# A change to a kernel

A Trainium2 kernel in raw Bass. Each change is traced through the code before it is run; then its result is given, and at the end why.

## The inputs

The reference program's inputs, by name, type and shape:

~~~text
L0_attn_x: float32 [16, 256, 128]
L0_attn_Wq: float32 [128, 128]
L0_attn_bq: float32 [128]
L0_attn_Wk: float32 [128, 32]
L0_attn_bk: float32 [32]
L0_attn_Wv: float32 [128, 32]
L0_attn_bv: float32 [32]
L0_attn_Wo: float32 [128, 128]
L0_attn_bo: float32 [128]
L0_ffn_gate_w: float32 [8, 128]
L0_ffn_experts_gate_up: float32 [8, 352, 128]
L0_ffn_experts_down: float32 [8, 128, 176]
L0_ffn_shared_gate_w: float32 [352, 128]
L0_ffn_shared_up_w: float32 [352, 128]
L0_ffn_shared_down_w: float32 [128, 352]
L0_ffn_shared_expert_gate_w: float32 [1, 128]
L1_attn_W_DQ: float32 [128, 32]
L1_attn_b_DQ: float32 [32]
L1_attn_W_UQ: float32 [32, 1024]
L1_attn_b_UQ: float32 [1024]
L1_attn_W_DKV: float32 [128, 32]
L1_attn_b_DKV: float32 [32]
L1_attn_W_UK: float32 [32, 1024]
L1_attn_b_UK: float32 [1024]
L1_attn_W_UV: float32 [32, 1024]
L1_attn_b_UV: float32 [1024]
L1_attn_W_QR: float32 [32, 256]
L1_attn_b_QR: float32 [256]
L1_attn_W_KR: float32 [128, 32]
L1_attn_b_KR: float32 [32]
L1_attn_W_O: float32 [1024, 128]
L1_attn_b_O: float32 [128]
L1_ffn_W1: float32 [128, 32]
L1_ffn_b1: float32 [32]
L1_ffn_W2: float32 [32, 8]
L1_ffn_b2: float32 [8]
L1_ffn_Wa: float32 [8, 128, 512]
L1_ffn_Wb: float32 [8, 512, 128]
~~~

## The kernel

This version passes the check below. Parts that the changes do not touch are left out, as marked.

~~~python
from collections import namedtuple
from contextlib import ExitStack
import numpy as np
import concourse.bass as bass
from concourse import mybir
F32 = mybir.dt.float32
F32R = mybir.dt.float32r
I32 = mybir.dt.int32
ALU = mybir.AluOpType
ACT = mybir.ActivationFunctionType
AX = mybir.AxisListType
P = 128
H = 128
NB, SEQ = 16, 256
NT = NB * SEQ // P
TPB = SEQ // P
TPC = 4
NC = NT // TPC
EPS = 1e-5
E0, I0, SI0, TOP0 = 8, 176, 352, 2
MT0 = -(-(E0 * I0 + SI0) // P)
NG0 = E0 + 1
GC = NG0 + 1
# ... lines 24 to 35 left out
def wait(eng, sem, value, start=0):
    if not (isinstance(value, int) and value <= 0):
        eng.wait_ge(sem, start + value)
# ... lines 39 to 57 left out
def program(nc, a, out, stages):
    ctx = ExitStack()
    with ctx:
        def sb(name, shape, dt=F32):
            return ctx.enter_context(nc.sbuf_tensor(name, shape, dt))
        def sems(prefix, which):
            return names({n: ctx.enter_context(nc.semaphore(f"{prefix}_{n}")) for n in which.split()})
        PS = ctx.enter_context(nc.psum_tensor("PS", [P, 8, 512], F32))
        def bank(k, n=1):
            return PS[:, k:k + n, :].rearrange("p b n -> p (b n)")
        X = sb("X", [P, NT, H])
        xt_at = nc.sbuf_base
        XT = sb("XT", [P, NT * P])
        XHI = sb("XHI", [P, NT * P], F32R)
        XLO = sb("XLO", [P, NT * P], F32R)
        XN = sb("XN", [P, 2, TPC, H])
# ... lines 74 to 78 left out
        WU = [sb(f"WU{i}", [P, MT0 * P], F32R) for i in range(2)]
        WD = [sb(f"WD{i}", [P, MT0, H], F32R) for i in range(2)]
        SEL = sb("SEL", [P, 2 * P], F32R)
# ... lines 82 to 84 left out
        AR = sb("AR", [P, 7936])
# ... lines 86 to 103 left out
        G = sems("all", "x_in0 x_in1 x_in2 x_in3 small_in up_in raw_in split stats_new zeroed table out_done")
        T = {}
        for name, n in SMALL.items():
            T[name] = small(n)
        T = names(T)
# ... lines 109 to 117 left out
        rev, ident, ones = T.rev, T.ident, T.ones
        block = ctx.enter_context(nc.Block())
        def keep_busy(pe, o, count):
            for _ in range(count):
                pe.matmul(o[:, 0:P], ident, ident, start=True, stop=True)
# ... lines 123 to 131 left out
        N = sems("next", "chain ln var rstd nb xn tr xt")
# ... lines 133 to 212 left out
        XTC = XT[:, 0:1024].rearrange("p (u n) -> p u n", u=2)
# ... lines 214 to 237 left out
        SHARED = (E0 * I0) // P
        def w_count(c, m):
            return 2 * c + m // SHARED + 1
        def on_act(n, c):
            return TPC if n == 0 else 0 if c < AHEAD else 2 if c < 4 else 3
# ... lines 243 to 245 left out
        def part_done(n, k):
            sem, count = x_done(n)
            return sem, count if k else count - (NC // 2 if n == 0 else TPC // TPB)
# ... lines 249 to 281 left out
        def x_stats(q):
            v = nc.vector
            v.wait_ge((G.x_in0, G.x_in1, G.x_in2, G.x_in3)[q], 16)
            for c in (2 * q, 2 * q + 1):
                for t in range(TPC):
                    last = v.bn_stats(STAT[:, c * TPC + t, :], X[:, c * TPC + t, :])
                last.then_inc(G.stats_new, 1)
        def normed_dve(n, c):
            S, D = ST[n], counts(n)
            v = nc.vector
            if on_act(n, c) == TPC:
# ... lines 293 to 297 left out
            for t in range(on_act(n, c), TPC):
                k = c * TPC + t
                last = v.tensor_scalar(XN[:, c % 2, t, :], X[:, k, :], RSTD[:, k:k + 1], NBIAS[:, k:k + 1], ALU.mult, ALU.add)
            last.then_inc(S.xn, 1)
        def f0_norm_dve(n):
# ... lines 303 to 309 left out
                stats_in(n, 1)
            else:
                stats_in(n, 1)
# ... lines 313 to 319 stand in the diff
                if n == 0 and c == 0 or n and c == NC - 3:
                    scale_in(n, 1)
                if c + 2 < NC:
                    normed_dve(n, c + 2)
                if c > 0:
                    logits_out(n, c - 1)
                if n == 0 and c == 2:
                    gate_logits(v, n, gates, 0)
                if c == 3:
                    gate_share(v, n, gates, 0)
                if c in (3, 5):
                    gate_best(v, n, gates, 0, c // 5)
                if c in (4, 6):
# ... lines 333 to 366 stand in the diff
                pe.wait_ge(S.xna, D.xna + c + 1 - (AHEAD if n else 0))
            if n and c < 2:
                pe.wait_ge(ST[n - 1].smax, NS0 * NB)
# ... lines 370 to 406 stand in the diff
            return x[:, half(h)].unsqueeze(2).to_broadcast([P, half(h).stop - half(h).start, n])
        def gate_tensors(h):
            ts = half(h)
            if h:
                return PR[:, ts], EQ[:, ts], P2[:, ts]
            return tuple(bank(6)[:, i * 64:(i + 1) * 64].rearrange("p (t e) -> p t e", t=HEAD * TPC) for i in range(3))
        def gate_logits(v, n, ch, h):
            S, ts = ST[n], half(h)
            pr, eq, p2 = gate_tensors(h)
            v.wait_ge(S.lg_dve, counts(n).lg_dve + (NC if h else HEAD))
            ch.link(v.tensor_reduce(T1[:, ts], LG[:, ts, 0:E0], AX.X, ALU.max))
            v.tensor_tensor(pr, LG[:, ts, 0:E0], bh(T1, h, E0), ALU.subtract).then_inc(S.p_max, 1)
        def gate_exps(n, h):
# ... lines 420 to 424 left out
            act.activation(SG[:, ts], LG[:, ts, E0], ACT.Exp, scale=-1.0).then_inc(S.p_exp, 1)
        def gate_share(v, n, ch, h, parts=(0, 1, 2)):
            S, D, ts = ST[n], counts(n), half(h)
            pr, eq, p2 = gate_tensors(h)
            if 0 in parts:
                v.wait_ge(S.p_exp, D.p_exp + 2 * h + 2)
                ch.link(v.tensor_reduce(T1[:, ts], pr, AX.X, ALU.add))
            if 1 in parts:
                ch.link(v.reciprocal(T2[:, ts], T1[:, ts]))
            if 2 in parts:
                ch.link(v.tensor_tensor(pr, pr, bh(T2, h, E0), ALU.mult))
        def gate_best(v, n, ch, h, k, parts=(0, 1, 2)):
            ts = half(h)
            pr, eq, p2 = gate_tensors(h)
            src = p2 if k else pr
            if 0 in parts:
                ch.link(v.tensor_reduce(T1[:, ts], src, AX.X, ALU.max))
            if 1 in parts:
                ch.link(v.tensor_tensor(eq, src, bh(T1, h, E0), ALU.is_equal))
            if 2 in parts:
                ch.link(v.tensor_tensor(eq, eq, rev.unsqueeze(1).to_broadcast([P, ts.stop - ts.start, E0]), ALU.mult))
        def gate_first(v, n, ch, h, k, parts=(0, 1, 2)):
            ts = half(h)
            pr, eq, p2 = gate_tensors(h)
            if 0 in parts:
                ch.link(v.tensor_reduce(T2[:, ts], eq, AX.X, ALU.max))
            if 1 in parts and k == 0:
                ch.link(v.tensor_tensor(OH[:, ts], eq, bh(T2, h, E0), ALU.is_equal))
            if 2 in parts and k == 0:
                ch.link(v.scalar_tensor_tensor(p2.rearrange("p t e -> p (t e)"), OH[:, ts].rearrange("p t e -> p (t e)"),
                                               -2.0, pr.rearrange("p t e -> p (t e)"), ALU.mult, ALU.add))
            if 1 in parts and k:
                ch.link(v.tensor_tensor(eq, eq, bh(T2, h, E0), ALU.is_equal))
            if 2 in parts and k:
                ch.link(v.tensor_tensor(OH[:, ts], eq, OH[:, ts], ALU.add))
        def gate_weights(v, n, ch, h, parts=(0, 1, 2, 3)):
            S, ts = ST[n], half(h)
            pr, eq, p2 = gate_tensors(h)
            if 0 in parts:
                v.tensor_tensor(WALL[:, ts, 0:E0], pr, OH[:, ts], ALU.mult)
            if 1 in parts:
                ch.link(v.tensor_scalar(SG[:, ts], SG[:, ts], 1.0, None, ALU.add))
            if 2 in parts:
                ch.link(v.reciprocal(T1[:, ts], SG[:, ts]))
            if 3 in parts:
                v.tensor_copy(WALL[:, ts, E0:NG0], T1[:, ts].unsqueeze(2)).then_inc(S.w_all, 1)
        def wt_place(r):
            return (bank(7), slice((r + 1) * 512, (r + 2) * 512)) if r else (bank(6, 2), slice(0, 1024))
        def wt_turn(n, r):
            S, D = ST[n], counts(n)
            pe = nc.tensor
            pe.wait_ge(S.w_all, D.w_all + (2 if r else 1))
            o, at = wt_place(r)
            wait(pe, S.wt_lo, r, D.wt_lo)
            if r in (1, 2, 4, 6):
                pe.wait_ge(S.x_new, D.x_new + r // 2 + 1)
            for t in range(at.start // P, at.stop // P):
                last = pe.transpose(o[0:NG0, t * P - at.start:(t + 1) * P - at.start], WALL[:, t, :], ident)
            last.then_inc(S.wt_pe, 1)
        def wt_high(n, r):
            S, D = ST[n], counts(n)
            o, at = wt_place(r)
            nc.scalar.wait_ge(S.wt_pe, D.wt_pe + r + 1)
            nc.scalar.activation(WTS[0:NG0, at], o[0:NG0, :], ACT.Copy).then_inc(S.wt_hi, 1)
        def wt_low(n, r):
            S, D = ST[n], counts(n)
            o, at = wt_place(r)
            nc.vector.wait_ge(S.wt_hi, D.wt_hi + r + 1)
            nc.vector.tensor_tensor(WTS[32:32 + NG0, at], o[0:NG0, :], WTS[0:NG0, at].bitcast(F32),
                                    ALU.subtract).then_inc(S.wt_lo, 1)
        LATE_ROWS = (MT0 + 9, 2 * MT0 + 8, 2 * MT0 + 11, 3 * MT0 + 8, 3 * MT0 + 11, 4 * MT0 + 8)
        def late_pe(n, c, m):
# ... lines 497 to 520 stand in the diff
            if k - 2 in LATE_ROWS:
                wt_low(n, 1 + LATE_ROWS.index(k - 2))
        def f0_norm_pe(n):
            S, D = ST[n], counts(n)
            pe = nc.tensor
            if n:
# ... lines 527 to 536 stand in the diff
        def f0_norm_act(n):
            if n == 0:
# ... lines 539 to 545 stand in the diff
                if n == 0 and c == 0:
                    root_in(n, 1)
                if c + 2 < NC:
                    normed_in(n, c + 2)
        def f0_dve(n):
# ... lines 551 to 553 left out
            def back(c):
                v.wait_ge(S.back, D.back + c + 1)
                xs = X[:, bass.ds(c * TPC, TPC), :]
                v.tensor_tensor(xs, xs, bank(7).rearrange("p (t h) -> p t h", t=TPC), ALU.add).then_inc(S.x_new, 1)
                v.wait_ge(S.x_new, D.x_new + c + 1)
                for t in range(TPC):
                    last = v.bn_stats(STAT[:, c * TPC + t, :], X[:, c * TPC + t, :])
                last.then_inc(S.st_new, 1)
                if ahead(n):
                    v.wait_ge(S.st_new, D.st_new + c + 1)
                    for k in range(c * TPC, (c + 1) * TPC):
                        last = v.bn_aggr(MV[:, k, :], STAT[:, k, :])
                    last.then_inc(N.ln, 1)
            def next_bias(c):
                ts = slice(c * TPC, (c + 1) * TPC)
                v.wait_ge(N.rstd, normed_before(n) + c + 1)
                v.scalar_tensor_tensor(NBIAS[:, ts], MV[:, ts, 0], -1.0, RSTD[:, ts], ALU.mult, ALU.mult).then_inc(N.nb, 1)
            def next_low(c):
                F, E = ST[n + 1], counts(n + 1)
                at = slice(c * 512, (c + 1) * 512)
                v.wait_ge(F.xhi, E.xhi + c + 1)
                v.tensor_tensor(XLO[:, at], bank(7), XHI[:, at].bitcast(F32), ALU.subtract).then_inc(F.xlo, 1)
                v.tensor_reduce(POOL[:, 2 * c:2 * c + 2], bank(7).rearrange("p (b q) -> p b q", b=2), AX.X, ALU.add)\
                    .then_inc(N.xt, 1)
# ... lines 578 to 583 stand in the diff
                    v.wait_ge(S.prod, D.prod + k + 1)
                    if k == 0:
                        wt_low(n, 0)
                    v.wait_ge(S.w_pe, D.w_pe + w_count(c, m))
                    wait(v, S.h_lo, k - 1, D.h_lo)
                    v.tensor_tensor(GAT[:, m % 2, :], PRD[:, m % 2, :], bank(4 + m // SHARED), ALU.mult).then_inc(S.gated, 1)
                    if m == 7 and not first:
                        back(c - 1)
                    if ahead(n) and m == 10 and not first:
# ... lines 593 to 601 left out
            if to_zones(n):
                next_low(NC - 2)
                for e in DVE_LO[0:2]:
# ... lines 605 to 610 stand in the diff
            def chunk(c):
                for m in range(MT0):
                    k = MT0 * c + m
                    g.wait_ge(S.h_hi, D.h_hi + k + 1)
# ... lines 615 to 620 stand in the diff
                        add_out_bias(g, n + 1, c - 2)
                    if to_zones(n) and c == 5 and m in (10, 12):
                        low_part(n + 1, 6, m // 12)
# ... lines 624 to 632 left out
            if ahead(n):
                next_power(g, n, NC - 1, TPC)
        def f0_act(n):
# ... lines 636 to 638 left out
            def high(c, m):
# ... lines 640 to 642 left out
                act.activation(HH[k % 3], GAT[:, m % 2, :], ACT.Copy).then_inc(S.h_hi, 1)
            def acc_copy(c):
                act.wait_ge(S.down, D.down + MT0 * c + MT0)
                wait(act, S.back, c, D.back)
                act.activation(acc(n), bank(6), ACT.Copy, scale=0.5).then_inc(S.acc_copied, 1)
            def next_normed(c, t):
# ... lines 649 to 651 left out
                k = c * TPC + t
                ins = act.activation(normed_rows(n, c)[:, t, :], X[:, k, :], ACT.Identity, scale=RSTD[:, k:k + 1],
                                     bias=NBIAS[:, k:k + 1])
                if t == TPC - 1:
                    ins.then_inc(N.xn, 1)
            def next_copy(c):
                act.wait_ge(N.tr, turned_before(n) + c + 1)
                at = slice(c * 512, (c + 1) * 512)
                if to_zones(n):
                    act.activation(XHI[:, at], bank(7), ACT.Copy).then_inc(ST[n + 1].xhi, 1)
                else:
                    act.activation(XT[:, at], bank(7), ACT.Copy).then_inc(N.xt, 1)
            def chunk(c, first):
                for m in range(MT0):
                    k = MT0 * c + m
                    if ahead(n) and m == 2 and c > 1:
                        next_copy(c - 2)
                    if m == 3 and not first:
                        acc_copy(c - 1)
# ... lines 671 to 676 stand in the diff
                        high_part(n + 1, 7, m // 7)
                    if m == 1 and first:
                        wt_high(n, 0)
# ... lines 680 to 684 left out
                    elif not first:
                        high(c - 1, MT0 - 1)
                    if ahead(n) and m > 10 and not first:
                        next_normed(c - 1, m - 11)
                    if ahead(n) and m == MT0 - 1 and not first:
                        next_normed(c - 1, TPC - 1)
# ... lines 691 to 699 left out
            acc_copy(NC - 1)
            FRONT["act"] = names(dict(next_normed=next_normed, next_copy=next_copy))
        def f0_pe(n):
# ... lines 703 to 709 stand in the diff
                last.then_inc(sem, 1)
            def up(c, m):
                k = MT0 * c + m
                wait(pe, S.silu, k - 1, D.silu)
                product(bank(m % 2), WG, m, c, S.g_pe)
                wait(pe, S.prod, k - 1, D.prod)
                product(bank(2 + m % 2), WU, m, c, S.u_pe)
# ... lines 717 to 723 stand in the diff
            def down(c, m):
# ... lines 725 to 732 stand in the diff
                                     stop=(m == MT0 - 1 and j == 2))
                last.then_inc(S.down, 1)
            def back(c):
                pe.wait_ge(S.acc_copied, D.acc_copied + c + 1)
                wait(pe, S.x_new, c, D.x_new)
                if ahead(n):
                    wait(pe, N.xt, c, turned_before(n))
                for t in range(TPC):
# ... lines 741 to 749 stand in the diff
                        down(c, m - 3)
                    elif not first:
                        down(c - 1, MT0 - 3 + m)
                    if m == 5 and not first:
# ... lines 754 to 759 left out
            def next_turn(c):
                pe.wait_ge(N.xn, normed_before(n) + c + 1)
                if c < 4:
                    pe.wait_ge(S.wt_lo, D.wt_lo + (2, 4, 6, 7)[c])
# ... lines 764 to 776 stand in the diff
            if ahead(n):
                next_turn(NC - 2)
            down(NC - 1, MT0 - 2)
# ... lines 780 to 791 left out
        XNB = XN.rearrange("p u t h -> p (u t) h")[:, 2:4, :]
# ... lines 793 to 800 left out
        QX0 = XN.rearrange("p u t h -> p (u t h)")
        QS0 = [XHI[:, u * 1024:(u + 1) * 1024] for u in range(3)]
        QH0 = XHI[:, 3072:4096]
        KS0 = [XLO[:, u * 1024:(u + 1) * 1024].rearrange("p (g k) -> p g k", g=4) for u in range(3)]
        KH0 = XLO[:, 3072:3328]
        NS0 = NH0
        def add_out_bias(g, n, c):
            g.wait_ge(N.xn, normed_before(n - 1) + c + 1)
            xs = X[:, c * TPC:(c + 1) * TPC, :]
            g.tensor_tensor(xs, xs, T.bo.unsqueeze(1).to_broadcast([P, TPC, H]), ALU.add).then_inc(ST[n].xb, 1)
# ... lines 811 to 820 left out
        def a0_pe(n):
            S = ST[n]
            pe = nc.tensor
            def key_value(b):
                pe.wait_ge(N.xt, turned_before(n - 1) + b // 2 + 1)
# ... lines 826 to 941 left out
        def a0_act(n):
# ... lines 943 to 960 left out
            def rounded(b, half):
                act.wait_ge(S.qx, 2 * b + half + 1)
                at = slice(half * 512, (half + 1) * 512)
                act.activation(QH0[:, at], QX0[:, at], ACT.Copy).then_inc(S.qh, 1)
# ... lines 965 to 971 left out
            def out_sums(b, half):
                act.wait_ge(S.av, 4 * b + 2 * half + 2)
                wait(act, S.ot, 2 * b + half - 1)
                act.activation(OS[:, half * 512:(half + 1) * 512], bank(6 + half), ACT.Copy).then_inc(S.os, 1)
            def turned(b):
                act.wait_ge(S.aot_pe, b + 1)
                wait(act, S.out, b)
                act.activation(AOT0, bank(7)[:, 0:SEQ], ACT.Copy).then_inc(S.aot, 1)
# ... lines 980 to 1013 left out
        def a0_dve(n):
# ... lines 1015 to 1045 left out
            def maxima(b):
# ... lines 1047 to 1053 left out
                v.tensor_tensor(mm[:, :, 25], MX, MH.bitcast(F32), ALU.subtract).then_inc(S.mm, 1)
# ... lines 1055 to 1173 left out
        def a1_pe(n):
            S = ST[n]
            pe = nc.tensor
            def project(b):
                pe.wait_ge(N.xt, turned_before(n - 1) + b + 1)
# ... lines 1179 to 1230 left out
            def values(b, g):
                pe.wait_ge(S.exp, NS1 * b + 4 * g + 4)
                if g == 0:
                    pe.wait_ge(S.v, b + 1)
                    wait(pe, S.ao, 2 * b - 1)
                    wait(pe, N.xt, b - 1, turned_before(n))
# ... lines 1237 to 1329 left out
        def a1_act(n):
# ... lines 1331 to 1340 left out
            def head_keys(b, q):
                act.wait_ge(S.kp_pe, NQ1 * b + q + 1)
                wait(act, S.kp_lo, NQ1 * b + q - 1)
                act.activation(KH1[:, q % 2 * 512:(q % 2 + 1) * 512], bank(4 + q % 2), ACT.Copy).then_inc(S.kp_hi, 1)
# ... lines 1345 to 1351 left out
            def out_sums(b, g):
                act.wait_ge(S.av, 2 * b + g + 1)
                wait(act, S.ot, 2 * b + g - 1)
                act.activation(OS[:, g * 512:(g + 1) * 512], bank(6 + g), ACT.Copy).then_inc(S.os, 1)
            def turned(b):
                act.wait_ge(S.aot_pe, b + 1)
                wait(act, S.out, b)
                act.activation(AOT1, bank(7), ACT.Copy).then_inc(S.aot, 1)
            def next_copy(b):
                act.wait_ge(N.tr, turned_before(n) + b + 1)
                act.activation(xf_of(b), bank(6)[:, 0:SEQ], ACT.Copy, accum_out=POOL[:, b:b + 1]).then_inc(N.xt, 1)
# ... lines 1363 to 1393 left out
        def a1_dve(n):
# ... lines 1395 to 1402 left out
            def low_inputs(b):
                v.wait_ge(S.qh, b + 1)
                wait(v, S.kp_pe, NQ1 * b)
                v.scalar_tensor_tensor(KXL1[0:64, :], projected(b)[0][0:64, 0:SEQ], B1K2[0:64, :], KXH1[0:64, :].bitcast(F32),
                                       ALU.add, ALU.subtract).then_inc(S.kl, 1)
# ... lines 1408 to 1422 left out
            def maxima(b):
# ... lines 1424 to 1431 left out
                v.tensor_tensor(MM1[:, :, MAX_AT + NH1:MAX_AT + 2 * NH1], mx, mh, ALU.subtract).then_inc(S.mm, 1)
# ... lines 1433 to 1515 left out
        def prep_sp(n):
            S = ST[n]
            nc.sync.dma_start(RAWA, a.w1[:, 0:RAW1_A]).then_inc(S.raw_in, 16)
# ... lines 1519 to 1521 left out
        def prep_pe_heads(n, r, js=range(4)):
# ... lines 1523 to 1525 left out
            pe.wait_ge(S.raw_in, 16)
            pe.wait_ge(F.gated, B.gated + (tiles0 if r else tiles0 - MT0 + SHARED))
# ... lines 1528 to 1552 left out
        def prep_act_heads(n):
# ... lines 1554 to 1556 left out
            act.wait_ge(ST[n - 1].z_lo2, DVE_LO.index(2) + 1)
            act.activation(BSA[0:64, :], bank(4, 2)[0:64, :], ACT.Copy)
        def prep_act(n):
# ... lines 1560 to 1564 left out
            act.activation(BSB[0:64, :], heads[0:64, :], ACT.Copy).then_inc(S.prep_hi, 1)
            act.activation(B1K2[0:64, :], T.b1k[0:64, :], ACT.Copy)
            act.activation(B1K2[64:P, :], T.b1k[0:64, :], ACT.Copy).then_inc(S.prep_copy, 1)
            act.wait_ge(S.prep_pe, 2)
            act.activation(cg, bank(6)[:, 0:2 * H], ACT.Copy).then_inc(S.prep_copy, 1)
            act.activation(cb[0:1, :], bank(6)[0:1, 2 * H:3 * H], ACT.Copy).then_inc(S.prep_copy, 1)
        def prep_act_bias(n):
# ... lines 1572 to 1574 left out
            act.activation(CBB, bank(6)[:, 3 * H:4 * H], ACT.Copy).then_inc(S.prep_copy, 1)
        def prep_dve(n):
# ... lines 1577 to 1581 left out
            v.tensor_tensor(BSB[96:97, :], heads[64:65, :], BSB[64:65, :].bitcast(F32), ALU.subtract).then_inc(S.prep_lo, 1)
        def prep_pool_early(n):
            S = ST[n]
            g = nc.gpsimd
            g.wait_ge(ST[stages.index("a0")].xb, NC)
# ... lines 1587 to 1652 left out
        def early_high(n, c):
# ... lines 1654 to 1656 left out
            act.wait_ge(N.xt, turned_before(n - 1) + 2 * c + 2)
            at = slice(c * 512, (c + 1) * 512)
            act.activation(XLO[:, at], XF[:, at], ACT.Copy).then_inc(S.xhi, 1)
        def early_low(n):
            S, D = ST[n], counts(n)
            g = nc.gpsimd
            for c in range(4):
                g.wait_ge(S.xhi, D.xhi + c + 1)
                at = slice(c * 512, (c + 1) * 512)
                g.tensor_tensor(XHI[:, at], XF[:, at], XLO[:, at].bitcast(F32), ALU.subtract).then_inc(S.xlo, 1)
        def split_high(n, e):
# ... lines 1668 to 1671 left out
            act.activation(ZW[:, e, :, 0, :], raw_zone(e), ACT.Copy).then_inc(S.z_hi, 1)
# ... lines 1673 to 1681 left out
        def low_part(n, e, i):
            S, D, F, B = ST[n], counts(n), ST[n - 1], counts(n - 1)
            g = nc.gpsimd
            g.wait_ge(S.z_hi, D.z_hi + HIGHS.index(e) + 1)
# ... lines 1686 to 1689 left out
        def split_low(eng, n, e, sem):
            S, D = ST[n], counts(n)
            eng.wait_ge(S.z_hi, D.z_hi + HIGHS.index(e) + 1)
            eng.tensor_tensor(ZW[:, e, :, 1, :], raw_zone(e), ZW[:, e, :, 0, :].bitcast(F32), ALU.subtract).then_inc(sem, 1)
# ... lines 1694 to 1712 left out
        def route_logits(v, n, part, o, rows):
# ... lines 1714 to 1717 left out
            v.tensor_scalar(LR[r], LR[r], R1[r], None, ALU.subtract).then_inc(ST[n].sub, 1)
# ... lines 1719 to 1758 left out
        def early_route_pe(n, m, at):
            pe = nc.tensor
            F, B = ST[n - 1], counts(n - 1)
            if m == at.tokens:
                pe.wait_ge(N.xt, turned_before(n - 1) + at.ready)
# ... lines 1764 to 1797 left out
        def f1_pe(n):
# ... lines 1799 to 1808 left out
            def up(z):
# ... lines 1810 to 1814 left out
                if z % (2 * TOP1) == 0:
                    pe.wait_ge(S.xlo, D.xlo + z // (2 * TOP1) + 1)
# ... lines 1817 to 1840 left out
            def back(b):
                pe.wait_ge(S.sum, D.sum + b + 1)
                if early(n):
                    wait(pe, N.xt, b - 1, turned_before(n))
                else:
                    wait(pe, S.x_new, b - 1, D.x_new)
                if resident and b == 0 or b == 1 and not resident:
                    pe.wait_ge(N.xt, turned_before(n))
# ... lines 1849 to 1865 left out
            for z in range(2 if resident else 0, NZ):
# ... lines 1867 to 1878 left out
                if z == 11:
                    pe.wait_ge(N.xt, turned_before(n))
# ... lines 1881 to 1894 left out
        def f1_act(n):
# ... lines 1896 to 1921 left out
            def sums(b):
                act.wait_ge(S.z_pe, D.z_pe + TOP1 * (b + 1))
                wait(act, S.back, b - 1, D.back)
                act.activation(SUMT[:, b % 2, :], bank(4 + b % 2)[:, 0:SEQ], ACT.Copy).then_inc(S.sum, 1)
# ... lines 1926 to 1950 left out
        def f1_dve(n):
# ... lines 1952 to 1972 left out
            def low(z, h):
                v.wait_ge(S.h_hi, D.h_hi + 2 * z + h + 1)
                wait(v, S.z_pe, z - 2, D.z_pe)
                at = slice(h * 512, (h + 1) * 512)
                v.scalar_tensor_tensor(LB[z % 3][:, at], bank(z % 2 * 2 + h), W48[:, z:z + 1], HB[z % 3][:, at].bitcast(F32),
                                       ALU.mult, ALU.subtract).then_inc(S.h_lo, 1)
# ... lines 1979 to 1993 left out
            def next_copy(b):
                v.wait_ge(N.tr, turned_before(n) + b + 1)
                v.tensor_copy(XF[:, b * SEQ:(b + 1) * SEQ], bank(6 + b % 2)[:, SEQ:2 * SEQ]).then_inc(N.xt, 1)
            def late_low(c):
                v.wait_ge(S.xhi, D.xhi + c + 1)
                at = slice(c * 512, (c + 1) * 512)
                v.tensor_tensor(XHI[:, at], XF[:, at], XLO[:, at].bitcast(F32), ALU.subtract).then_inc(S.xlo, 1)
# ... lines 2001 to 2077 left out
        PER, TILES0 = P // E0, E0 * I0 // P
        DOWN_RUNS = []
        for e in range(E0):
            first = TILES0 * e
            while first < TILES0 * (e + 1):
                last = min(TILES0 * (e + 1), (first // E0 + 1) * E0)
                DOWN_RUNS.append((e, first, last))
                first = last
        RAW = ar(2048, 3 * MT0 * P)
        RAWS = XT[:, 1024:1024 + MT0 * P]
        @block.sync
        def _(sp):
            xv = a.x.rearrange("b (t p) h -> p (b t) h", p=P)
            for q, sem in enumerate((G.x_in0, G.x_in1, G.x_in2, G.x_in3)):
                sp.dma_start(X[:, q * 8:(q + 1) * 8, :], xv[:, q * 8:(q + 1) * 8, :]).then_inc(sem, 16)
                if q == 1:
                    sp.dma_start(SM[:, 0:SMALL_N], a.small).then_inc(G.small_in, 16)
            w = MT0 * P
            sp.dma_start(RAW[:, 0:2 * w], a.w0[:, 0:2 * w]).then_inc(G.up_in, 16)
            sp.dma_start(RAW[:, 2 * w + E0 * I0:3 * w], a.w0[:, 2 * w + E0 * I0:3 * w]).then_inc(G.raw_in, 16)
            for e, first, last in DOWN_RUNS:
                part = slice(first % E0 * PER, (first % E0 + last - first) * PER)
                at = 2 * w + (first - TILES0 * e) * P
                sp.dma_start(RAW[e * PER:(e + 1) * PER, at:at + (last - first) * P].rearrange("t (q h) -> t q h", h=P),
                             a.w0[part, 2 * w + first // E0 * P:2 * w + (first // E0 + 1) * P]
                             .rearrange("(q t) h -> t q h", t=PER)).then_inc(G.raw_in, 16)
            sp.dma_start(RAWS, a.sel).then_inc(G.raw_in, 16)
# ... lines 2105 to 2109 left out
            for q in range(4):
                sp.wait_ge(L.x_new, counts(len(stages) - 1).x_new + runs[stages[-1]] // 4 * (q + 1))
                sp.dma_start(ov[:, q * 8:(q + 1) * 8, :], X[:, q * 8:(q + 1) * 8, :]).then_inc(G.out_done, 16)
            sp.wait_ge(G.out_done, 64)
        @block.gpsimd
        def _(g):
            g.memset(WTS[:, :].bitcast(F32), 0.0)
            g.memset(POWER, -0.5)
            g.memset(SM[:, va_at:va_at + 768], 0.0).then_inc(G.zeroed, 1)
            g.wait_ge(G.zeroed, 1)
            g.memset(SM[:, va_at + HD0:va_at + 768:32], 1.0).then_inc(G.zeroed, 1)
            g.wait_ge(G.up_in, 16)
            w, routed = MT0 * P, E0 * I0
            def dealt(i):
                return RAW[:, i * w:i * w + routed].rearrange("p (e m t) -> p m e t", e=E0, t=PER)
            def tiles(x):
                return x[:, 0:routed].rearrange("p (m e t) -> p m e t", e=E0, t=PER)
            for i, W in enumerate((WG, WU)):
                g.tensor_copy(tiles(W[0]), dealt(i))
                last = g.tensor_copy(W[0][:, routed:w], RAW[:, i * w + routed:(i + 1) * w])
            last.then_inc(G.zeroed, 1)
            g.wait_ge(G.zeroed, 3)
# ... lines 2132 to 2153 stand in the diff
        def _(act):
            act.wait_ge(G.small_in, 16)
            act.wait_ge(G.zeroed, 2)
            act.activation(LN[:, 3, 0:1], T.eps, ACT.Sqrt).then_inc(G.table, 1)
            act.wait_ge(G.table, 1)
# ... lines 2159 to 2161 left out
        def _(pe):
            pe.wait_ge(G.small_in, 16)
# ... lines 2164 to 2166 left out
        def _(v):
            x_stats(0)
            x_stats(1)
            v.wait_ge(G.small_in, 16)
# ... lines 2171 to 2252 left out
        at = h * P + 32 * (h % 4)
# ... lines 2254 to 2274 left out
~~~

## The check

Each version is built for the chip and then run in the instruction-level simulator with its race detector on. The run must end, and the outputs must be finite and agree with the reference within bounds. A version can fail by a data race, a semaphore race, a deadlock, NaN or inf, wrong values, a read of memory that it has not written, or a refusal by the build. The simulator fills memory that was never written with NaN and refuses most reads of bytes that still belong to an earlier tile.

## Change 1, to the kernel above

~~~diff
--- before.py
+++ after.py
@@ -313,7 +313,7 @@
             gates = Chain(v, S.gate_chain, D.gate_chain)
             if n:
                 gate_logits(v, n, gates, 0)
-            for c in range(3 if n else 0, NC):
+            for c in range(3 if n else 0, front(n)):
                 if n == 0:
                     copy_in(n, c)
                 low(n, c)
@@ -333,34 +333,47 @@
                     gate_first(v, n, gates, 0, c // 6)
                 if c == 6:
                     gate_weights(v, n, gates, 0)
-            logits_out(n, NC - 1)
+            logits_out(n, front(n) - 1)
+            if n == 0:
+                gate_first(v, n, gates, 0, 0)
+                gate_best(v, n, gates, 0, 1)
+                gate_first(v, n, gates, 0, 1)
+                gate_weights(v, n, gates, 0)
             return gates
-        def turned_in(c):
-            return bank(c % 4)
-        def logits_in(c):
-            return bank(4 + c % 2)[:, 0:TPC * GC]
+        FRONT_C = NC // 2
+        TURN_AT, LOGITS_AT = (0, 2, 4, 6), (3, 5, 7, 9)
+        def front(n):
+            return NC if n else FRONT_C
+        def turned_in(n, c):
+            return bank(c % 4) if c < front(n) else bank(7)
+        def logits_in(n, c):
+            return bank(4 + c % 2 if c < front(n) else 5)[:, 0:TPC * GC]
+        def behind(n, c, m, at, later=0):
+            if n or c or m - later not in at:
+                return None
+            return FRONT_C + at.index(m - later)
         def copy_in(n, c):
             S, D = ST[n], counts(n)
             v = nc.vector
             v.wait_ge(S.xhi, D.xhi + c + 1)
             wait(v, S.lg_pe, c - 1, D.lg_pe)
-            v.tensor_copy(XTC[:, c % 2, :], turned_in(c)).then_inc(S.xt, 1)
+            v.tensor_copy(XTC[:, c % 2, :], turned_in(n, c)).then_inc(S.xt, 1)
         def low(n, c):
             S, D = ST[n], counts(n)
             v = nc.vector
             v.wait_ge(S.xhi, D.xhi + c + 1)
-            v.tensor_tensor(XLO[:, c * 512:(c + 1) * 512], turned_in(c), XHI[:, c * 512:(c + 1) * 512].bitcast(F32),
+            v.tensor_tensor(XLO[:, c * 512:(c + 1) * 512], turned_in(n, c), XHI[:, c * 512:(c + 1) * 512].bitcast(F32),
                             ALU.subtract).then_inc(S.xlo, 1)
         def logits_out(n, c):
             S, D = ST[n], counts(n)
             v = nc.vector
             v.wait_ge(S.lg_pe, D.lg_pe + c + 1)
             v.tensor_copy(LG[:, c * TPC:(c + 1) * TPC, :],
-                          logits_in(c).rearrange("p (t e) -> p t e", t=TPC)).then_inc(S.lg_dve, 1)
+                          logits_in(n, c).rearrange("p (t e) -> p t e", t=TPC)).then_inc(S.lg_dve, 1)
         def turn_in(n, c):
             S, D = ST[n], counts(n)
             pe = nc.tensor
-            wait(pe, S.xlo, c - 3, D.xlo)
+            wait(pe, S.xlo, c - 3 if c < front(n) else c, D.xlo)
             if on_act(n, c) < TPC:
                 pe.wait_ge(S.xn, D.xn + c + 1)
             if on_act(n, c):
@@ -370,37 +383,39 @@
             elif n and c < 4:
                 pe.wait_ge(ST[n - 1].exp, NS0 * NB)
             for t in range(TPC):
-                last = pe.transpose(turned_in(c)[:, t * P:(t + 1) * P], XN[:, c % 2, t, :], ident)
+                last = pe.transpose(turned_in(n, c)[:, t * P:(t + 1) * P], XN[:, c % 2, t, :], ident)
             last.then_inc(S.tr, 1)
         def logits(n, c):
             S, D = ST[n], counts(n)
             pe = nc.tensor
             pe.wait_ge(S.xt, D.xt + c + 1)
-            wait(pe, S.lg_dve, c - 1, D.lg_dve)
+            wait(pe, S.lg_dve, c - 1 if c < front(n) else c, D.lg_dve)
             if n and c < 2:
                 pe.wait_ge(ST[n - 1].qs2, 2 * NB)
             for t in range(TPC):
-                last = pe.matmul(logits_in(c)[:, t * GC:(t + 1) * GC], XTC[:, c % 2, t * P:(t + 1) * P], T.gw,
+                last = pe.matmul(logits_in(n, c)[:, t * GC:(t + 1) * GC], XTC[:, c % 2, t * P:(t + 1) * P], T.gw,
                                  start=True, stop=True)
             last.then_inc(S.lg_pe, 1)
-        def normed_in(n, c):
+        def normed_in(n, c, first=0, count=TPC):
             S, D = ST[n], counts(n)
             act = nc.scalar
             act.wait_ge(S.nbias, D.nbias + (2 if c * TPC >= part_of(n, 1).start else 1))
             wait(act, S.tr, c - 1, D.tr)
-            for t in range(on_act(n, c)):
+            ts = range(first, min(first + count, on_act(n, c)))
+            for t in ts:
                 k = c * TPC + t
                 last = act.activation(XN[:, c % 2, t, :], X[:, k, :], ACT.Identity, scale=RSTD[:, k:k + 1],
                                       bias=NBIAS[:, k:k + 1])
-            last.then_inc(S.xna, 1)
+            if ts.stop == on_act(n, c):
+                last.then_inc(S.xna, 1)
         def copies_in(n, c):
             S, D = ST[n], counts(n)
             act = nc.scalar
             act.wait_ge(S.tr, D.tr + c + 1)
             if n:
                 wait(act, S.lg_pe, c - 1, D.lg_pe)
-                act.activation(XTC[:, c % 2, :], turned_in(c), ACT.Copy).then_inc(S.xt, 1)
-            act.activation(XHI[:, c * 512:(c + 1) * 512], turned_in(c), ACT.Copy).then_inc(S.xhi, 1)
+                act.activation(XTC[:, c % 2, :], turned_in(n, c), ACT.Copy).then_inc(S.xt, 1)
+            act.activation(XHI[:, c * 512:(c + 1) * 512], turned_in(n, c), ACT.Copy).then_inc(S.xhi, 1)
         def half(h):
             return slice(HEAD * TPC, NT) if h else slice(0, HEAD * TPC)
         def bh(x, h, n):
@@ -497,24 +512,30 @@
             if MT0 * c + m in LATE_ROWS:
                 wt_turn(n, 1 + LATE_ROWS.index(MT0 * c + m))
         def late_act(n, c, m):
-            if MT0 * c + m == 5:
+            if MT0 * c + m == (5 if n else 14):
                 gate_exps(n, 1)
             if MT0 * c + m - 1 in LATE_ROWS:
                 wt_high(n, 1 + LATE_ROWS.index(MT0 * c + m - 1))
         def late_dve(n, ch, c, m):
             v = nc.vector
             k = MT0 * c + m
-            if k == 2:
+            if k == (2 if n else 12):
                 gate_logits(v, n, ch, 1)
-            if k in (6, 7):
+            if n == 0 and k == 15:
+                gate_share(v, n, ch, 1)
+            if n == 0 and k in (16, 18):
+                gate_best(v, n, ch, 1, k // 18)
+            if n == 0 and k in (17, 19):
+                gate_first(v, n, ch, 1, k // 19)
+            if n and k in (6, 7):
                 gate_share(v, n, ch, 1, ((0, 1), (2,))[k - 6])
-            if 8 <= k < 11:
+            if n and 8 <= k < 11:
                 gate_best(v, n, ch, 1, 0, (k - 8,))
-            if 11 <= k < 14:
+            if n and 11 <= k < 14:
                 gate_first(v, n, ch, 1, 0, (k - 11,))
-            if 14 <= k < 17:
+            if n and 14 <= k < 17:
                 gate_best(v, n, ch, 1, 1, (k - 14,))
-            if 17 <= k < 20:
+            if n and 17 <= k < 20:
                 gate_first(v, n, ch, 1, 1, (k - 17,))
             if k in (20, 22):
                 gate_weights(v, n, ch, 1, ((0, 1), (2, 3))[(k - 20) // 2])
@@ -527,10 +548,10 @@
                 logits(n, 2)
             else:
                 keep_busy(pe, bank(3), 6)
-            for c in range(4 if n else 0, NC):
+            for c in range(4 if n else 0, front(n)):
                 if c > 0:
                     wait(pe, S.xlo, c - 3, D.xlo)
-                    keep_busy(pe, turned_in(c), 4)
+                    keep_busy(pe, turned_in(n, c), 4)
                 turn_in(n, c)
                 if c > 0:
                     logits(n, c - 1)
@@ -539,7 +560,7 @@
                 root_in(n, 0)
                 normed_in(n, 0)
                 normed_in(n, 1)
-            for c in range(3 if n else 0, NC):
+            for c in range(3 if n else 0, front(n)):
                 copies_in(n, c)
                 if c == 3:
                     gate_exps(n, 0)
@@ -578,6 +599,11 @@
             def chunk(c, first):
                 for m in range(MT0):
                     k = MT0 * c + m
+                    if behind(n, c, m, TURN_AT, 1):
+                        copy_in(n, behind(n, c, m, TURN_AT, 1))
+                        low(n, behind(n, c, m, TURN_AT, 1))
+                    if behind(n, c, m, LOGITS_AT, 1):
+                        logits_out(n, behind(n, c, m, LOGITS_AT, 1))
                     v.wait_ge(S.silu, D.silu + k + 1)
                     v.wait_ge(S.u_pe, D.u_pe + k + 1)
                     v.tensor_tensor(PRD[:, m % 2, :], SIL[:, m % 2, :], bank(2 + m % 2), ALU.mult).then_inc(S.prod, 1)
@@ -605,6 +631,14 @@
                     split_low(v, n + 1, e, ST[n + 1].z_lo2)
             back(NC - 1)
             FRONT["dve"] = names(dict(next_bias=next_bias, next_low=next_low))
+        def split_down(g, q):
+            w = MT0 * P
+            at = slice(q * w // 4, (q + 1) * w // 4)
+            hi, lo = (W.rearrange("p m h -> p (m h)")[:, at] for W in WD)
+            raw = AR[:, 2048 + 2 * w:2048 + 3 * w][:, at]
+            g.tensor_copy(hi, raw).then_inc(G.zeroed, 1)
+            g.wait_ge(G.zeroed, 4 + q)
+            g.tensor_tensor(lo, raw, hi.bitcast(F32), ALU.subtract).then_inc(G.split, 1)
         def f0_pool(n):
             S, D = ST[n], counts(n)
             g = nc.gpsimd
@@ -615,6 +649,8 @@
                     wait(g, S.down, k - 2, D.down)
                     g.tensor_tensor(HL[k % 3], GAT[:, m % 2, :], HH[k % 3].bitcast(F32),
                                     ALU.subtract).then_inc(S.h_lo, 1)
+                    if n == 0 and k in (1, 4, 7):
+                        split_down(g, 1 + k // 3)
                     if ahead(n) and m == 7 and c > 0:
                         next_power(g, n, c - 1, TPC)
                     if to_attention(n) and m == 11 and c > 1:
@@ -671,6 +707,10 @@
                     if to_zones(n):
                         early_route_act(n + 1, k, ROUTE_F0)
                     late_act(n, c, m)
+                    if behind(n, c, m, TURN_AT, 1):
+                        copies_in(n, behind(n, c, m, TURN_AT, 1))
+                    if n == 0 and c == 0 and m in (1, 2, 3, 4):
+                        normed_in(n, 6 + m // 3, (m - 1) % 2 * 2, 2)
                     if to_zones(n) and c == 5 and m in (6, 8):
                         high_part(n + 1, 6, m // 8)
                     if to_zones(n) and c == NC - 1 and m in (5, 7):
@@ -703,7 +743,11 @@
             S, D = ST[n], counts(n)
             pe = nc.tensor
             f0_norm_pe(n)
+            def split_part(n, c, m, up):
+                if n == 0 and c == 0:
+                    pe.wait_ge(G.split, 2 + min(m // 4, 2) + m // SHARED if up else 1)
             def product(out, w, m, c, sem):
+                split_part(n, c, m, w is WU)
                 for j, (i, x) in enumerate(((0, XHI), (0, XLO), (1, XHI))):
                     last = pe.matmul(out, w[i][:, m * P:(m + 1) * P], x[:, bass.ds(c * 512, 512)],
                                      start=(j == 0), stop=(j == 2))
@@ -717,7 +761,8 @@
             def gates(c, s):
                 pe.wait_ge(S.wt_lo, D.wt_lo + max(1, c))
                 if c == 0:
-                    pe.wait_ge(S.lg_dve, D.lg_dve + NC)
+                    pe.wait_ge(S.lg_dve, D.lg_dve + (NC if s else front(n)))
+                    pe.wait_ge(G.split, 6)
                 wait(pe, S.gated, MT0 * c if s else MT0 * (c - 1) + SHARED, D.gated)
                 pe.matmul(bank(4 + s), SEL[:, s * P:(s + 1) * P], WTS[:, bass.ds(c * 512, 512)],
                           start=True, stop=True).then_inc(S.w_pe, 1)
@@ -725,8 +770,8 @@
                 k = MT0 * c + m
                 if m == 0:
                     wait(pe, S.acc_copied, c, D.acc_copied)
-                if k == 0:
-                    pe.wait_ge(G.split, 2)
+                if n == 0 and c == 0:
+                    pe.wait_ge(G.split, 7 + ((m + 1) * P - 1) // (MT0 * P // 4))
                 pe.wait_ge(S.h_lo, D.h_lo + k + 1)
                 for j, (i, h) in enumerate(((0, HH), (0, HL), (1, HH))):
                     last = pe.matmul(bank(6), WD[i][:, m, :], h[k % 3], start=(m == 0 and j == 0),
@@ -741,9 +786,15 @@
                     last = pe.transpose(bank(7)[:, t * P:(t + 1) * P], acc(n)[:, t * P:(t + 1) * P], ident)
                 last.then_inc(S.back, 1)
             def chunk(c, first):
+                if c == 1:
+                    pe.wait_ge(S.xlo, D.xlo + NC)
                 for m in range(MT0):
                     if not first or m > 1:
                         up(c, m)
+                    if behind(n, c, m, TURN_AT):
+                        turn_in(n, behind(n, c, m, TURN_AT))
+                    if behind(n, c, m, LOGITS_AT):
+                        logits(n, behind(n, c, m, LOGITS_AT))
                     if m in (2 if first else 0, SHARED):
                         gates(c, m // SHARED)
                     if m >= 3:
@@ -764,13 +815,17 @@
                 for t in range(TPC):
                     last = pe.transpose(bank(7)[:, t * P:(t + 1) * P], normed_rows(n, c)[:, t, :], ident)
                 last.then_inc(N.tr, 1)
-            pe.wait_ge(G.split, 1)
-            pe.wait_ge(S.xlo, D.xlo + NC - 1)
+            pe.wait_ge(S.xlo, D.xlo + front(n) - 1)
+            if n == 0:
+                logits(n, front(n) - 1)
             up(0, 0)
-            logits(n, NC - 1)
-            wt_turn(n, 0)
-            pe.wait_ge(S.xlo, D.xlo + NC)
+            if n:
+                logits(n, front(n) - 1)
+                wt_turn(n, 0)
+            pe.wait_ge(S.xlo, D.xlo + front(n))
             up(0, 1)
+            if n == 0:
+                wt_turn(n, 0)
             for c in range(NC):
                 chunk(c, c == 0)
             down(NC - 1, MT0 - 3)
@@ -2132,22 +2187,16 @@
             for i, W in enumerate((WG, WU)):
                 for at in range(0, TILES0, 4):
                     m = slice(at, min(at + 4, TILES0))
-                    g.tensor_tensor(tiles(W[1])[:, m], dealt(i)[:, m], tiles(W[0])[:, m].bitcast(F32), ALU.subtract)
-                last = g.tensor_tensor(W[1][:, routed:w], RAW[:, i * w + routed:(i + 1) * w], W[0][:, routed:w].bitcast(F32),
-                                       ALU.subtract)
-                if i == 0:
-                    g.wait_ge(G.raw_in, 16 * (2 + len(DOWN_RUNS)))
-                    g.tensor_copy(SEL[:, 0:P].rearrange("p (e t) -> p e t", e=E0),
-                                  RAWS[:, 0:routed].rearrange("p (e i) -> p e i", e=E0)[:, :, 0:PER])
-                    g.tensor_copy(SEL[:, P:2 * P], RAWS[:, routed:routed + P])
-            last.then_inc(G.split, 1)
-            hi, lo = (W.rearrange("p m h -> p (m h)") for W in WD)
-            g.tensor_copy(hi, RAW[:, 2 * w:3 * w]).then_inc(G.zeroed, 1)
-            g.wait_ge(G.zeroed, 4)
-            for at in range(0, w, w // 4):
-                last = g.tensor_tensor(lo[:, at:at + w // 4], RAW[:, 2 * w + at:2 * w + at + w // 4],
-                                       hi[:, at:at + w // 4].bitcast(F32), ALU.subtract)
-            last.then_inc(G.split, 1)
+                    last = g.tensor_tensor(tiles(W[1])[:, m], dealt(i)[:, m], tiles(W[0])[:, m].bitcast(F32), ALU.subtract)
+                    if i:
+                        last.then_inc(G.split, 1)
+                g.tensor_tensor(W[1][:, routed:w], RAW[:, i * w + routed:(i + 1) * w], W[0][:, routed:w].bitcast(F32),
+                                ALU.subtract).then_inc(G.split, 1)
+            g.wait_ge(G.raw_in, 16 * (2 + len(DOWN_RUNS)))
+            g.tensor_copy(SEL[:, 0:P].rearrange("p (e t) -> p e t", e=E0),
+                          RAWS[:, 0:routed].rearrange("p (e i) -> p e i", e=E0)[:, :, 0:PER])
+            g.tensor_copy(SEL[:, P:2 * P], RAWS[:, routed:routed + P]).then_inc(G.split, 1)
+            split_down(g, 0)
             for n, kind in enumerate(stages):
                 {"f0": f0_pool, "f1": f1_pool, "a0": a0_pool, "a1": a1_pool}[kind](n)
         @block.scalar
~~~

### Trace

**Step 1, hunks in order.**
- `f0_norm_dve`: for n=0 the loop covers c=0..3. The rest of the half-0 gate follows it.
- `front`, `turned_in`, `logits_in`, `behind`: for n=0, c>=4 turns use bank 7 and logits use bank 5. `turn_in` waits `xlo` >= c and `logits` waits `lg_dve` >= c.
- `normed_in` gains `first` and `count`; `xna` rises on the last piece only.
- `late_act`, `late_dve`: for n=0 the half-1 gate moves to k=12..19.
- `f0_norm_pe`, `f0_norm_act`: loops shortened to `front(n)`.
- `f0_dve` chunk: `copy_in`/`low`/`logits_out` at the start of some m.
- `split_down` and `f0_pool`: WD is split in quarters, three of them at k=1, 4, 7. They touch AR, WD, `zeroed`, `split`.
- `f0_act` chunk: `copies_in` at m=1,3,5,7 and `normed_in(6..7)` at m=1..4.
- `f0_pe`: split waits per tile, `turn_in` at m=0,2,4,6, `logits` at m=3,5,7,9, and a new prologue order.
- Pool block: `split` increments become finer.

**Step 2, constants.** NT=32, NC=8 and FRONT_C=4. MT0 = ceil(1760/128) = 14 and SHARED=11. The reshape of a 64-wide slice with 8 experts makes HEAD*TPC=8, so HEAD=2.

**Step 3, do the `split` counts match?** WG gives 1. WU gives 2, 3, 4 for tile groups 0-3, 4-7, 8-10, then 5 for the shared tiles. Waits are `2 + min(m // 4, 2) + m // SHARED`: m=0 gives 2, m=4 gives 3, m=8 gives 4, m=11 gives 5. SEL gives 6, and `gates` waits for 6. Quarters of 448 columns give 7..10. `down(0,3)` reaches column 511 and waits 7 + 511//448 = 8; `down(0,13)` waits 7 + 1791//448 = 10. `zeroed` stands at 3 before `split_down(0)`, whose copy makes it 4, and `4 + q` follows it. These counts agree.

**Step 4, does AR still hold raw WD when working tiles are written?** Raw WD is AR[5632:7424], now read until Pool k=7. The placement of HH, HL, SIL, PRD and GAT is in lines left out, so nothing is concluded.

**Step 5, prologue for n=0.** PE issues turns 0..3 and logits 0..2, waits `xlo` >= 3, then issues `logits(3)` and `up(0,0)`. After `xlo` >= 4 come `up(0,1)` and `wt_turn(0,0)`. DVE reaches `logits_out(3)` once `lg_pe` is 4, finishes the half-0 gate and raises `w_all` to 1. `gate_logits` needs `lg_dve` >= 2 and `gate_exps(0)` stands at ACT c=3. The prologue completes, with `xlo` at 4.

**Step 6, `normed_in` pieces.** ACT m=1 issues (6,0,2), whose stop 2 does not increment; m=2 issues (6,2,2), whose stop 4 does. m=3 and m=4 do the same for 7. Tile 6 waits `tr` >= 5, which is `turn_in(4)`; tile 7 waits `tr` >= 6. The slot parity is guarded by those waits.

**Step 7, bank 7 at PE m=0.** `wt_place(0)` is `(bank(6, 2), slice(0, 1024))`, so transposes for t=4..7 fill bank 7, rows 0..8. The next PE instructions are `turn_in(0,4)`, with waits `xlo` >= 4 and `xna` >= 5, both of which can already be met. It has no wait on `wt_hi` or `wt_lo`. It writes all of bank 7. On ACT, m=1 has `copies_in(4)` first, waiting `tr` >= 5, and only afterwards `if m == 1 and first: wt_high(n, 0)`. So `wt_high` always reads bank 7 after it holds turned tokens, and WTS columns 512..1023 take wrong gate weights. Semaphores order these accesses, so this gives wrong numbers without a race. The fault is real if the run gets to its end.

**Step 8, does the interleave progress?** The first PE trips of chunk 0 are:
- m=0: `up` skipped, `turn_in(4)`, `tr`=5.
- m=1: nothing among the printed calls blocks.
- m=2: `up(0,2)` waits `silu` >= 1 and `prod` >= 1, both reachable. Then `behind(0,0,2,TURN_AT)` = 4 + 1 = 5, so `turn_in(0,5)`. Only after that comes `if m in (2 if first else 0, SHARED): gates(c, m // SHARED)`.

The wait in `turn_in(0,5)` is `wait(pe, S.xlo, c - 3 if c < front(n) else c, D.xlo)`, thus `xlo` >= 5. At this point it is 4, and the fifth increment is `low(0,4)`.

**Step 9, where is `low(0,4)`?** On DVE it is at m=1, since `behind(n, c, m, TURN_AT, 1)` needs m-1=0. DVE must first finish m=0:
- `silu` >= 1 and `u_pe` >= 1, then PRD, `prod`=1;
- `wt_low(n, 0)`, which waits `wt_hi` >= 1; ACT m=1 supplies it, with `tr` at 5 and `silu` 1 already issued, subject to ACT lines left out;
- `v.wait_ge(S.w_pe, D.w_pe + w_count(c, m))` with `w_count(0,0)` = 0 + 0 + 1 = 1.

`w_pe` is incremented only in `gates`, whose first call for chunk 0 is at PE m=2, behind `turn_in(0,5)`. Could it run ahead? The Trainium skill's tensor page states that matmuls stay in program order and only weight loads are pulled ahead; the semaphore wait holds the PE stream.

The cycle is therefore: PE `turn_in(0,5)` needs `xlo` 5; DVE `low(0,4)` is queued behind the GAT multiply of k=0; that multiply needs `w_pe` 1; `gates(0,0)` is queued behind `turn_in(0,5)`.

**Step 10, can another source break the cycle?** For n=0, `D.xlo` and `D.w_pe` belong to the first stage. `low` is called for c=0..3 in the front and for 4..7 in the chunk. Line 584 onwards shows the GAT wait in the same trip as PRD, so the multiply is not delayed past m=1. The old kernel made all eight `low` calls before the chunks, which is why the gates at m=2 were harmless. In the new order the wait is never met.

**Step 11, remaining places.** `logits_out(7)` at DVE m=10 and `gates(0,1)` at PE m=11, waiting `lg_dve` >= 8, protect bank 5. The half-1 gate at k=12 waits `lg_dve` >= 8, supplied at m=10. `gate_exps` at k=14 precedes the share at k=15. These close, though they lie beyond the stop.

**Step 12, weighing.** The cycle of steps 8 and 9 holds on every schedule, in the first chunk of the first stage, provided that stage is f0. The overwritten gate weights of step 7 would appear only in a finished output. The forecast is a hang of PE and DVE, met before any value can be compared.

Verdict before the run: it deadlocks (chance of passing: 3 in 100).

### Result

The version deadlocked.

~~~text
DeadlockException: Deadlock detected!
simulate(): machine quiescent with 12 timeline(s) still parked — deadlock:
  Core 0: DVE waits for PE, PE waits for DVE.
  Core 0: DVE is stuck at I-18949 (TensorTensor, kernel.py:615): f0_w_pe (Sem142) is 0 and must be >= 1. PE I-7813 (Matmult, kernel.py:767) would add 1, but comes 6 instructions after I-7805, where PE is stuck; 31 more instructions would add to it.
  Core 0: PE is stuck at I-7805 (EventSemaphore, just before kernel.py:386): f0_xlo (Sem131) is 4 and must be >= 5. DVE I-18954 (TensorTensor, kernel.py:365) would add 1, but comes 3 instructions after I-18949, where DVE is stuck; 11 more instructions would add to it.
  Core 0: SP is stuck at I-88 (DMACopy, kernel.py:1573): f0_w_all (Sem136) is 1 and must be >= 4. DVE I-19183 (TensorCopy, kernel.py:485) would add 1, but comes 134 instructions after I-18949, where DVE is stuck; 2 more 
~~~

## Trying a fix

Steps 8 and 9 found this cycle: PE stops at f0_xlo 4, needing 5; DVE stops at f0_w_pe 0, needing 1. SP's cut line only follows. Turns must start after gates(0,0), which also cures step 7's bank 7 overwrite; `normed_in` must shift with them, and logits finish before gates(0,1).

~~~diff
--- before.py
+++ after.py
@@ -342,5 +342,5 @@
             return gates
         FRONT_C = NC // 2
-        TURN_AT, LOGITS_AT = (0, 2, 4, 6), (3, 5, 7, 9)
+        TURN_AT, LOGITS_AT = (3, 5, 7, 9), (4, 6, 8, 10)
         def front(n):
             return NC if n else FRONT_C
@@ -710,6 +710,6 @@
                     if behind(n, c, m, TURN_AT, 1):
                         copies_in(n, behind(n, c, m, TURN_AT, 1))
-                    if n == 0 and c == 0 and m in (1, 2, 3, 4):
-                        normed_in(n, 6 + m // 3, (m - 1) % 2 * 2, 2)
+                    if n == 0 and c == 0 and m in (4, 5, 6, 7):
+                        normed_in(n, 6 + m // 6, m % 2 * 2, 2)
                     if to_zones(n) and c == 5 and m in (6, 8):
                         high_part(n + 1, 6, m // 8)
~~~

Turns at PE m=3, 5, 7, 9 follow gates(0,0), whose wt_lo wait frees bank 7. DVE copies at 4, 6, 8, 10 feed logits in those PE trips; logits_out(7) at DVE m=11 precedes that trip's GAT wait, so gates(0,1) can pass. Tile 6 is complete at ACT m=5 and tile 7 at m=7. The tightest link is m=10 to 11; the unprinted AR placement could still hide an overlap with raw weights. Chance of passing: 82 in 100.

The patched version passed the check.

The run confirms that chunk 0 ends without a race and with values in bounds; the patched version was not run on a chip. The patch cures both faults. "Turns must start after gates(0,0)" is too strong: the cycle needed only `turn_in(0, 5)` moved, and `turn_in(0, 4)` only had to spare bank 7 until `wt_low` had read it. A wait on `wt_lo` added at m=0 would not do by itself: ACT reaches `copies_in(0, 4)`, which needs that turn, before `wt_high`, so PE, ACT and DVE would wait in a ring. For the same reason `normed_in(0, 6)`, which also needs that turn, could not stay ahead of `wt_high` at ACT m=1. Compared with change 1, the patch moves the turns and the `normed_in` pieces three trips later and the logits one. No run tested the shifted `normed_in` or `LOGITS_AT` alone.

## Why change 1 failed

The rule comes from the code: each engine runs one in-order stream with blocking waits. The Trainium skill's PSUM page adds that matmuls start and complete in program order. Before the change every `turn_in` and `low` call came before the chunks. For bank 7, a semaphore orders only through its waits: `turn_in(0, 4)` had none on `wt_lo`. A chip would hang too, since the same waits are never met (not run).

The trace in hindsight. Steps 8 and 9 decided it, and their counts hold. Step 4 stayed open on left-out lines, and step 9 relied on unseen ACT lines for `wt_hi`; the result settles the latter, because DVE passed `wt_low` before it stopped. The wrong gate weights of step 7 follow from the printed order. The run had already passed `turn_in(0, 4)`, `wt_high` and `wt_low` when it stopped, but it ended before any output could be compared, so its message does not show them. The patched version avoids the overwrite by issuing `turn_in(0, 4)` after `gates(0, 0)`, which waits for `wt_lo`. Whether AR is reused safely is settled only for the patched version in the simulator.

To carry over. When work of a finished front phase is interleaved into a loop over several in-order engines, list for each new wait the instruction that meets it and everything queued before it, including calls later in the same trip on the waiting engine. Recheck also which bank contents were still unread when the moved write is issued.
